# A change to a kernel

A Trainium2 kernel in raw Bass. Each change is traced through the code before it is run; then its result is given, and at the end why.

## The inputs

From the reference program:

~~~python
kernel_name = 'mk_macaron_d1_jaxref_r8_71fec9'
~~~

The reference program's inputs, by name, type and shape:

~~~text
L0_attn_x: float32 [4, 1024, 128]
L0_attn_norm1_scale: float32 [128]
L0_attn_norm2_scale: float32 [128]
L0_attn_Wq: float32 [128, 128]
L0_attn_bq: float32 [128]
L0_attn_Wk: float32 [128, 128]
L0_attn_bk: float32 [128]
L0_attn_Wv: float32 [128, 128]
L0_attn_bv: float32 [128]
L0_attn_Wg: float32 [128, 128]
L0_attn_bg: float32 [128]
L0_attn_Wo: float32 [128, 128]
L0_attn_bo: float32 [128]
L0_attn_router_W: float32 [128, 8]
L0_attn_router_b: float32 [8]
L0_attn_W1: float32 [8, 128, 512]
L0_attn_b1: float32 [8, 512]
L0_attn_W2: float32 [8, 512, 128]
L0_attn_b2: float32 [8, 128]
L0_ffn_router_w: float32 [16, 128]
L0_ffn_gate_up_w: float32 [16, 128, 256]
L0_ffn_down_w: float32 [16, 128, 128]
L0_ffn_shared_gate_w: float32 [256, 128]
L0_ffn_shared_up_w: float32 [256, 128]
L0_ffn_shared_down_w: float32 [128, 256]
~~~

## The kernel

This version passes the check below. Parts that the changes do not touch are left out, as marked.

~~~python
from contextlib import ExitStack
import numpy as np
import concourse.bass as bass
from concourse import mybir
P = 128
D = 128
BATCH = 4
SEQ_TILES = 8
TILES = BATCH * SEQ_TILES
TOKENS = TILES * P
LN_EPS = 1e-5
FFN_EXPERTS = 16
FFN_HID = 128
SHARED = 256
FFN_TILES = 2 * TOKENS // P + FFN_EXPERTS - 1
PAIRS = (FFN_TILES + 1) // 2
MOE_EXPERTS = 8
MOE_HID = 512
HID_CHUNKS = MOE_HID // P
CAPACITY = int(1.25 * (TOKENS / MOE_EXPERTS))
CAP_TILES = CAPACITY // P
MOE_TILES = MOE_EXPERTS * CAP_TILES
MOE_ROWS = MOE_TILES * P
assert CAP_TILES * P == CAPACITY
HEADS = 16
DK = D // HEADS
CHUNK = 64
# ... lines 28 to 33 stand in the diff
BF16 = mybir.dt.bfloat16
F16 = mybir.dt.float16
I32 = mybir.dt.int32
ALU = mybir.AluOpType
ACT = mybir.ActivationFunctionType
AX = mybir.AxisListType.X
# ... lines 40 to 46 stand in the diff
for _name, _width in CONST_WIDTHS.items():
    CONST_AT[_name] = (_at, _at + _width)
    _at += _width
CONST_COLS = _at
CONST_FIRST = CONST_AT["restart"][0]
ID_SHIFT = TOKENS // 2
FAR = float(2 ** 20)
def constants():
# ... lines 55 to 57 left out
    c["headmask"] = (p[:, None] // DK == np.arange(D)[None] // DK)
    c["headcol"] = (p[:, None] // DK == np.arange(HEADS)[None])
    c["ones"] = np.ones((P, FFN_EXPERTS))
    c["rev"] = np.tile(FFN_EXPERTS - np.arange(FFN_EXPERTS), (P, 1))
    c["restart"] = np.tile((np.arange(FFN_EXPERTS * TILES) % TILES) != 0, (P, 1))
# ... lines 63 to 68 stand in the diff
    cos = np.cos(angle).reshape(SEQ_TILES, P, half).transpose(1, 0, 2)
    sin = np.sin(angle).reshape(SEQ_TILES, P, half).transpose(1, 0, 2)
    c["cos"] = np.concatenate([cos, cos], -1).reshape(P, -1)
    c["sin"] = np.concatenate([sin, -sin], -1).reshape(P, -1)
    c["minus_half"] = np.full((P, 2 * BATCH), -0.5)
    c["with_eps"] = np.tile(np.repeat([0.0, LN_EPS], BATCH), (P, 1))
    return np.concatenate([c[n].astype(np.float32) for n in CONST_WIDTHS], axis=1)
def constants16():
    p = np.arange(P)
    token = P * np.arange(TILES)[None] + p[:, None]
    return np.concatenate([-1.0 * (p[:, None] >= p[None]), np.tile(np.repeat(p, SIDE), (P, 1)),
# ... lines 80 to 82 left out
class Linked:
    def __init__(self, eng, done):
        self.eng, self.done, self.n = eng, done, 0
    def __call__(self, ins):
        self.n += 1
        ins.then_inc(self.done, 1)
        self.eng.wait_ge(self.done, self.n)
class Scope:
    sems = []
    def __init__(self, nc, tag):
        self.nc, self.tag, self.stack = nc, tag, ExitStack()
    def __enter__(self):
        return self
    def __exit__(self, *a):
        self.stack.close()
    def sb(self, name, shape, dt=F32):
        return self.stack.enter_context(self.nc.sbuf_tensor(f"{self.tag}_{name}", shape, dt))
    def ps(self, name, shape=(P, 512), dt=F32):
        return self.stack.enter_context(self.nc.psum_tensor(f"{self.tag}_{name}", list(shape), dt))
    def sem(self, name):
        Scope.sems.append(self.nc.alloc_semaphore(f"{self.tag}_{name}"))
        return Scope.sems[-1]
def free_semaphores(nc):
    nc.clear_and_free_semaphores(Scope.sems)
    Scope.sems = []
# ... lines 108 to 154 left out
        last = nc.vector.bn_stats(stats[:, b, :], x[:, b, :])
    link(last)
    for b in range(BATCH):
        last = nc.vector.bn_aggr(mean_var[:, b, :], stats[:, b, :])
    last.then_inc(ready, 1)
def top_two(nc, link, values, rev, one_hots, tops, scratch):
    same, first = scratch
    shape = list(values.shape)
    by_row = lambda ap: ap.unsqueeze(len(shape) - 1).to_broadcast(shape)
    rank = rev
    while len(rank.shape) < len(shape):
        rank = rank.unsqueeze(1)
    rank = rank.to_broadcast(shape)
    for k in range(2):
        link(nc.vector.tensor_reduce(tops[k], values, axis=AX, op=ALU.max))
        link(nc.vector.tensor_tensor(same, values, by_row(tops[k]), ALU.is_equal))
        link(nc.vector.tensor_tensor(same, same, rank, ALU.mult))
        link(nc.vector.tensor_reduce(first, same, axis=AX, op=ALU.max))
# ... lines 173 to 176 left out
    def __init__(self, s, rows, back_slot, gates, depth=2):
        self.rows, self.back_slot, self.gates, self.depth = rows, back_slot, gates, depth
        self.got = [s.sb(f"back{k}", [P, 2, BATCH, D]) for k in range(depth)]
        self.arrived = [s.sem(f"back_arrived{k}") for k in range(depth)]
        self.started = 0
        self.used, self.half = s.sem("back_used"), s.sem("back_half")
# ... lines 183 to 205 left out
        self.gates, self.depth = gates, depth
        self.got = [s.sb(f"pair{k}", [P, 2, BATCH, D]) for k in range(depth)]
        self.arrived = [s.sem(f"pair_arrived{k}") for k in range(depth)]
        self.used, self.half = s.sem("pair_used"), s.sem("pair_half")
    def load(self, sp, j):
        if j >= self.depth:
            sp.wait_ge(self.used, j - self.depth + 1)
        sp.dma_start(self.got[j % self.depth][:].rearrange("p k b d -> p (k b) d"), self.steps[j]
                     ).then_inc(self.arrived[j % self.depth], 16)
# ... lines 215 to 223 left out
def shared_down_of(nc, core, hid, down_ps):
    for b in range(BATCH):
        for h in range(2):
            last = nc.tensor.matmul(down_ps[:, b * D:(b + 1) * D], hid[:, h, b * P:(b + 1) * P],
                                    core.shared_down[:, h, :], start=(h == 0), stop=(h == 1))
    return last
class SharedUnits:
    def __init__(self, s, gate, up):
        self.gate, self.up = gate, up
        self.gate_ps = [s.ps(f"gate_ps{k}") for k in range(2)]
        self.up_ps = [s.ps(f"up_ps{k}") for k in range(2)]
        self.gate_done, self.up_done, self.kept = s.sem("unit_gate_done"), s.sem("unit_up_done"), s.sem("unit_kept")
    def product(self, nc, pe, core, n, first):
        j, h = divmod(n, 2)
        if n - first >= 2:
            pe.wait_ge(self.kept, n - first - 1)
        nc.tensor.matmul(self.gate_ps[n % 2][:], core.shared_gate[:, h * P:(h + 1) * P], core.norm_t[:, j, :],
                         start=True, stop=True).then_inc(self.gate_done, 1)
        nc.tensor.matmul(self.up_ps[n % 2][:], core.shared_up[:, h * P:(h + 1) * P], core.norm_t[:, j, :],
                         start=True, stop=True).then_inc(self.up_done, 1)
    def keep(self, nc, act, n, first):
        act.wait_ge(self.gate_done, n - first + 1)
# ... lines 246 to 251 stand in the diff
    units_after = {S: (0, FRONT_UNITS)} if shared else {}
    ring = 3
    with Scope(nc, tag) as s, nc.Block(no_gpsimd_drain=True) as block:
        norm = [s.sb(f"norm{k}", [P, BATCH, D]) for k in range(ring)]
        stats = [s.sb(f"stats{k}", [P, BATCH, 6]) for k in range(2)]
        mean_var = [s.sb(f"mean_var{k}", [P, BATCH, 2]) for k in range(2)]
        var_eps, neg_mean = s.sb("var_eps", [P, BATCH]), s.sb("neg_mean", [P, BATCH])
        rstd = [s.sb(f"rstd{k}", [P, BATCH]) for k in range(2)]
        offset = [s.sb(f"offset{k}", [P, BATCH]) for k in range(2)]
        logits = s.sb("logits", [P, BATCH, S, FFN_EXPERTS])
        same = s.sb("same", [P, BATCH, S, FFN_EXPERTS])
        first = s.sb("first", [P, BATCH, S])
        t_ps = [s.ps(f"t{k}") for k in range(2)]
        logits_ps = [s.ps(f"logits_ps{k}") for k in range(2)]
        units = SharedUnits(s, *shared) if shared else None
        stats_ready, scale_ready, pool_step, vec_step = (s.sem(n) for n in ("stats_ready", "scale_ready", "pool_step", "vec_step"))
        norm_ready, turned, turn_copied, logits_done, logits_read = (
            s.sem(n) for n in ("norm_ready", "turned", "turn_copied", "logits_done", "logits_read"))
        stored = [s.sem(f"stored{k}") for k in range(ring)]
        back = PairRows(s, *combine, depth=4) if combine else None
        rows = core.norm_rows.rearrange("(b j p) d -> j p b d", p=P, j=S)
# ... lines 273 to 296 left out
                link(pool.tensor_tensor(rstd[j % 2][:], var_eps[:], core.c("minus_half")[:, 0:BATCH], ALU.pow))
# ... lines 298 to 310 left out
            def copy_turned(j):
                act.wait_ge(turned, j + 1)
                nc.scalar.activation(core.norm_t[:, j, :], t_ps[j % 2][:], ACT.Copy).then_inc(turn_copied, 1)
            def copy_logits(j):
                act.wait_ge(logits_done, j + 1)
                nc.scalar.activation(logits[:, :, j, :], logits_ps[j % 2][:, 0:BATCH * FFN_EXPERTS].rearrange("p (b e) -> p b e", b=BATCH),
                                     ACT.Copy).then_inc(logits_read, 1)
# ... lines 318 to 334 left out
            def measure(j):
                xj = core.x[:, :, j, :]
                vec.wait_ge(core.x_loaded[j], 16)
                if back:
                    back.add(nc, vec, xj, j)
                if j >= 2:
                    vec.wait_ge(scale_ready, j - 1)
                statistics(nc, link, vec, xj, stats[j % 2], mean_var[j % 2], stats_ready)
            def choose(begin, end):
                here = slice(begin, end)
                vec.wait_ge(logits_read, end)
                top_two(nc, link, logits[:, :, here, :], core.c("rev"),
                        [core.pick[k].rearrange("p (b j) e -> p b j e", b=BATCH)[:, :, here, :] for k in range(2)],
                        [core.tops[:, k, :].rearrange("p (b j) -> p b j", b=BATCH)[:, :, here] for k in range(2)],
                        (same[:, :, here, :], first[:, :, here]))
# ... lines 350 to 356 left out
            def turn(j):
                pe.wait_ge(norm_ready, j + 1)
                if j >= 2:
                    pe.wait_ge(turn_copied, j - 1)
                for b in range(BATCH):
                    last = nc.tensor.transpose(t_ps[j % 2][:, b * P:(b + 1) * P], norm[j % ring][:, b, :], core.c("ident"))
                last.then_inc(turned, 1)
# ... lines 364 to 380 left out
def rank(nc, core, tag, pick, experts, tiles, capacity=None, load=None, shared=None):
# ... lines 382 to 384 left out
    with Scope(nc, tag) as s, nc.Block(no_gpsimd_drain=True) as block:
        both = s.sb("both", [P, experts, TILES], F16)
        upto = s.sb("upto", [P, experts, TILES])
        place = s.sb("place", [P, experts, TILES])
        work = s.sb("work", [P, experts, TILES])
        used_tiles, ends, base = (s.sb(n, [P, experts]) for n in ("used_tiles", "ends", "base"))
        rounded = s.sb("rounded", [P, experts], I32)
        picked = [s.sb(f"picked{k}", [P, TILES, experts]) for k in range(2)]
        place_ready, picked_ready, pool_picked = s.sem("place_ready"), s.sem("picked_ready"), s.sem("pool_picked")
        slot = s.sb("slot", [P, 2, TILES])
        slot_int, hi_int, lo_int = (s.sb(n, [P, choices], I32) for n in ("slot_int", "hi_int", "lo_int"))
        hi16, lo16 = (s.sb(n, [P, choices], F16) for n in ("hi16", "lo16"))
        second, taken, beyond, target = (s.sb(n, [P, tiles]) for n in ("second", "taken", "beyond", "target"))
# ... lines 398 to 405 left out
        whose = s.sb("whose", [P, 1])
        tanh = s.sb("tanh", [P, 2, TILES])
        behind_ps, total_ps, token_ps, whose_ps = (s.ps(n) for n in ("behind_ps", "total_ps", "token_ps", "whose_ps"))
        second_ps = s.ps("second_ps") if capacity else None
        units = SharedUnits(s, *shared) if shared else None
        both_ready, counted, vec_step, hi_ready, hi_hot_ready, hot_ready, hot_used, tokens_done = (
            s.sem(n) for n in ("both_ready", "counted", "vec_step", "hi_ready", "hi_hot_ready", "hot_ready", "hot_used", "tokens_done"))
        whose_ready, whose_turned, tanh_done = (s.sem(n) for n in ("whose_ready", "whose_turned", "tanh_done"))
        by_expert = lambda ap: ap.rearrange("p t e -> p e t")
        flat = lambda ap: ap.rearrange("p e t -> p (e t)")
        @block.sync
        def _(sp):
            if load:
                load(sp)
        if capacity is None:
            @block.scalar
            def _(act):
                nc.scalar.activation(tanh[:], core.tops[:], ACT.Tanh, scale=0.5).then_inc(tanh_done, 1)
                for n in range(FRONT_UNITS, UNITS if shared else 0):
                    units.keep(nc, act, n, FRONT_UNITS)
        @block.gpsimd
        def _(pool):
            pool.wait_ge(place_ready, 1)
            pool.tensor_tensor(picked[1][:], pick[1], place[:].rearrange("p e t -> p t e"), ALU.mult).then_inc(pool_picked, 1)
# ... lines 430 to 445 left out
                link(nc.vector.tensor_tensor_scan(ends[:], core.c("ones")[:, 0:experts], used_tiles[:], 0.0, ALU.mult, ALU.add))
# ... lines 447 to 449 left out
                nc.vector.tensor_scalar(base[0:tiles, :], ends[0:tiles, :], core.c("part")[0:tiles, :], None,
                                        ALU.is_le, ALU.add, accum_out=whose[0:tiles, :]).then_inc(whose_ready, 1)
# ... lines 452 to 454 left out
                nc.vector.tensor_tensor(place[:], place[:], spread(core.c("expert_base"), TILES), ALU.add).then_inc(place_ready, 1)
# ... lines 456 to 493 left out
                link(nc.vector.scalar_tensor_tensor(taken[:], taken[:], 0.0, core.c("empty_row"), ALU.is_equal, ALU.mult))
# ... lines 495 to 508 left out
                nc.tensor.matmul(whose_ps[0:1, 0:tiles], whose[0:tiles, :], core.c("ident")[0:tiles, 0:tiles],
                                 start=True, stop=True).then_inc(whose_turned, 1)
# ... lines 511 to 522 left out
def ffn_experts(nc, core, tag, prepare=False, shared=None):
    ring = 4
    width = lambda pair: min(2, FFN_TILES - 2 * pair)
    with Scope(nc, tag) as s, nc.Block(no_gpsimd_drain=True) as block:
        rows = [s.sb(f"rows{k}", [P, 2, D]) for k in range(ring)]
        rows_t = [s.sb(f"rows_t{k}", [P, 2 * P]) for k in range(2)]
        gate = [s.sb(f"gate{k}", [P, 2, FFN_HID]) for k in range(2)]
        hid = [s.sb(f"hid{k}", [P, 2, FFN_HID]) for k in range(2)]
        hid_t = [s.sb(f"hid_t{k}", [P, 2 * P]) for k in range(2)]
        out = [s.sb(f"out{k}", [P, 2, D]) for k in range(2)]
        t_ps, down_ps = s.ps("t_ps"), s.ps("down_ps")
        gu_ps = [s.ps(f"gu_ps{k}", [P, 2, 2 * FFN_HID]) for k in range(2)]
        ht_ps = [s.ps(f"ht_ps{k}") for k in range(2)]
        out_ps = [s.ps(f"out_ps{k}") for k in range(2)]
        arrived = [s.sem(f"arrived{k}") for k in range(ring)]
        stored = [s.sem(f"stored{k}") for k in range(2)]
        turned, turn_copied, gu_done, silu_done, hid_ready = (
            s.sem(n) for n in ("turned", "turn_copied", "gu_done", "silu_done", "hid_ready"))
        hid_turned, hid_copied, out_done, out_copied = (
            s.sem(n) for n in ("hid_turned", "hid_copied", "out_done", "out_copied"))
# ... lines 543 to 753 left out
        def _(sp):
            load(sp)
            for j in range(S):
                sp.wait_ge(sig["r2_ready"], j + 1)
                sp.dma_start(rows[j], r2[j % 2][:]).then_inc(r2_stored[j % 2], 16)
            for k in range(2):
                sp.wait_ge(r2_stored[k], 16 * (S // 2))
# ... lines 761 to 998 left out
            def turn(what, j, src):
                ring.claim(pe, what, j)
                for b in range(BATCH):
                    last = nc.tensor.transpose(ring.bank(what, j)[:, b * P:(b + 1) * P], src(b), core.c("ident"))
                ring.fill(last, what, j)
# ... lines 1004 to 1088 left out
def moe_experts(nc, core, tag):
# ... lines 1090 to 1093 left out
    with Scope(nc, tag) as s, nc.Block(no_gpsimd_drain=True) as block:
# ... lines 1095 to 1137 left out
            def turn(e):
                for k, (lo, hi) in enumerate(parts):
                    pe.wait_ge(arrived[e % 2][k], 16 * (hi - lo) * (e // 2 + 1))
                    if e >= 1:
                        pe.wait_ge(turn_copied, 2 * (e - 1) + k + 1)
                    for t in range(lo, hi):
                        last = nc.tensor.transpose(t_ps[k][:, (t - lo) * P:(t - lo + 1) * P], rows[e % 2][:, t, :], core.c("ident"))
                    last.then_inc(turned, 1)
# ... lines 1146 to 1181 left out
        def _(vec):
            def copy_turned(e):
                for k, (lo, hi) in enumerate(parts):
                    vec.wait_ge(turned, 2 * e + k + 1)
                    if e >= 2 and k == 0:
                        vec.wait_ge(hid_done, len(units) * (e - 1))
                    nc.vector.tensor_scalar(rows_t[e % 2][:, lo * P:hi * P], t_ps[k][:, 0:(hi - lo) * P], core.norm2[:], None, ALU.mult
                                            ).then_inc(turn_copied, 1)
            copy_turned(0)
            for e in range(MOE_EXPERTS):
                nc.vector.tensor_tensor(core.x[:, :, e, :], core.x[:, :, e, :], core.a1[:, :, e, :], ALU.add)
                if e + 1 < MOE_EXPERTS:
                    copy_turned(e + 1)
                for k, (lo, hi) in enumerate(parts):
                    vec.wait_ge(out_done, 2 * e + k + 1)
                    if k == 0 and e >= 2:
# ... lines 1198 to 1270 stand in the diff
        return stack.enter_context(nc.sbuf_tensor(f"core_{name}", shape, dt))
    core.x = sb("x", [P, BATCH, SEQ_TILES, D])
    core.a1 = sb("a1", [P, BATCH, SEQ_TILES, D])
    core.norm_t = core.a1[:].rearrange("p b j d -> p (b j d)").rearrange("p (j n) -> p j n", j=SEQ_TILES)
    core.const = sb("const", [P, CONST_COLS])
# ... lines 1276 to 1300 left out
    core.logits = sb("logits", [P, TILES, MOE_EXPERTS])
    core.gates = sb("gates", [P, 2, TILES])
    core.moe_gates = sb("moe_gates", [P, 2, TILES])
    core.back_slot = sb("back_slot", [P, 2, TILES], I32)
# ... lines 1305 to 1316 stand in the diff
    sem = lambda name: stack.enter_context(nc.semaphore(f"core_{name}"))
    core.x_loaded = [sem(f"x_loaded{j}") for j in range(SEQ_TILES)]
    core.const_loaded, core.shared_loaded, core.rank_loaded = sem("const_loaded"), sem("shared_loaded"), sem("rank_loaded")
    core.experts_loaded, core.bias_loaded = sem("experts_loaded"), sem("bias_loaded")
    core.attention_loaded, core.moe_loaded = sem("attention_loaded"), sem("moe_loaded")
    core.out_stored = sem("out_stored")
def build(nc, w, x, out):
    Scope.sems = []
    with ExitStack() as stack:
        core = allocate(nc, stack)
        add_semaphores(nc, core, stack)
        ffn_back = (core.ffn_out_rows, core.back_slot, core.gates)
        moe_back = (core.moe_pairs, core.moe_gates)
        with Scope(nc, "phase1") as first:
            shared = (first.sb("shared_gates", [P, UNITS, BATCH * P]), core.shared_ups)
            ffn_front(nc, core, "front1", load=lambda sp: load_first(sp, core, w, x), shared=shared)
            rank(nc, core, "rank1", core.pick, FFN_EXPERTS, 2 * PAIRS, load=lambda sp: load_rest(sp, core, w), shared=shared)
            ffn_experts(nc, core, "ffn1", prepare=True, shared=shared)
        free_semaphores(nc)
# ... lines 1336 to 1345 stand in the diff
    w1="W1", b1="b1", w2="W2", b2="b2",
)
FFN_PLAIN = dict(gate_up="gate_up_w", down="down_w")
FFN_TURNED = dict(ffn_router="router_w", shared_gate="shared_gate_w", shared_up="shared_up_w", shared_down="shared_down_w")
# ... lines 1350 to 1372 left out
~~~

## The check

Each version is built for the chip and then run in the instruction-level simulator with its race detector on. The run must end, and the outputs must be finite and agree with the reference within bounds. A version can fail by a data race, a semaphore race, a deadlock, NaN or inf, wrong values, a read of memory that it has not written, or a refusal by the build. The simulator fills memory that was never written with NaN and refuses most reads of bytes that still belong to an earlier tile.

## Change 1, to the kernel above

~~~diff
--- before.py
+++ after.py
@@ -28,6 +28,8 @@
 HOT, SIDE = 16, 2
 FRONT_UNITS, UNITS = 4, 2 * SEQ_TILES
 ATTENTION_AHEAD = (3, 5, 5, 7, 8, 8, 8, 8)
+GROUPS = 2 * BATCH + 1
+ROW = D + 1
 BIAS_COLS = 5 * D + MOE_EXPERTS * D
 DEN_EPS = 1e-6
 F32 = mybir.dt.float32
@@ -40,7 +42,8 @@
 CONST_WIDTHS = dict(
     ident=P, rev=FFN_EXPERTS, minus_half=2 * BATCH, with_eps=2 * BATCH,
     restart=FFN_EXPERTS * TILES, part=1, ones=FFN_EXPERTS,
-    expert_base=MOE_EXPERTS, empty_row=MOE_TILES, headmask=D, headcol=HEADS, cos=SEQ_TILES * DK, sin=SEQ_TILES * DK,
+    expert_base=MOE_EXPERTS, empty_row=MOE_TILES,
+    lead=FFN_EXPERTS, expert_row=FFN_EXPERTS, restart9=FFN_EXPERTS * GROUPS, codes=2 * TILES, spare_row=2 * PAIRS, headmask=D, headcol=HEADS, cos=SEQ_TILES * DK, sin=SEQ_TILES * DK,
 )
 CONST_AT = {}
 _at = 0
@@ -63,6 +66,11 @@
     c["part"] = p[:, None]
     c["empty_row"] = 2 * TOKENS + P * np.arange(MOE_TILES)[None] + p[:, None] - ID_SHIFT
     c["expert_base"] = np.tile(CAPACITY * np.arange(MOE_EXPERTS), (P, 1))
+    c["lead"] = np.tile(TOKENS // P * np.arange(FFN_EXPERTS), (P, 1))
+    c["expert_row"] = np.tile(TOKENS * np.arange(FFN_EXPERTS), (P, 1))
+    c["restart9"] = np.tile((np.arange(FFN_EXPERTS * GROUPS) % GROUPS) != 0, (P, 1))
+    c["codes"] = P * np.arange(2 * TILES)[None] + p[:, None]
+    c["spare_row"] = 2 * TOKENS + P * np.arange(2 * PAIRS)[None] + p[:, None]
     half = DK // 2
     inv = (1.0 / 10000.0 ** (np.arange(half, dtype=np.float32) / half)).astype(np.float32)
     angle = (np.arange(SEQ_TILES * P, dtype=np.float32)[:, None] * inv[None]).astype(np.float32)
@@ -246,6 +254,9 @@
         nc.scalar.activation(self.gate[:, n, :], self.gate_ps[n % 2][:], ACT.Silu)
         act.wait_ge(self.up_done, n - first + 1)
         nc.scalar.activation(self.up[:, n, :], self.up_ps[n % 2][:], ACT.Copy).then_inc(self.kept, 1)
+def units_at(i):
+    first = 2 * max(i - 2, 0)
+    return first, (2 * (i - 1) if i >= 2 else first)
 def ffn_front(nc, core, tag, combine=None, load=None, shared=None):
     S = SEQ_TILES
     choices_after = {5: ((0, 4),), 7: ((4, 7), (7, 8))} if combine else {7: ((0, 3), (3, 6), (6, 8))}
@@ -1198,73 +1209,383 @@
                         vec.wait_ge(stored[e % 2], 16 * CAP_TILES * (e // 2))
                     nc.vector.tensor_copy(out[e % 2][:, lo:hi, :], out_ps[k][:, 0:(hi - lo) * D].rearrange("p (t d) -> p t d", d=D)
                                           ).then_inc(out_copied, 1)
-def ffn_last(nc, core, tag, combine, out):
+def front_scatter(nc, core, tag, combine, shared):
+    S = SEQ_TILES
+    ring = 3
+    tiles = 2 * PAIRS
+    with Scope(nc, tag) as s, nc.Block(no_gpsimd_drain=True) as block:
+        norm = [s.sb(f"norm{k}", [P, 2, BATCH, ROW]) for k in range(ring)]
+        stats = [s.sb(f"stats{k}", [P, BATCH, 6]) for k in range(2)]
+        mean_var = [s.sb(f"mean_var{k}", [P, BATCH, 2]) for k in range(2)]
+        var_eps = [s.sb(f"var_eps{k}", [P, BATCH]) for k in range(2)]
+        neg_mean = [s.sb(f"neg_mean{k}", [P, BATCH]) for k in range(2)]
+        rstd = [s.sb(f"rstd{k}", [P, BATCH]) for k in range(2)]
+        offset = [s.sb(f"offset{k}", [P, BATCH]) for k in range(2)]
+        logits = s.sb("logits", [P, BATCH, S, FFN_EXPERTS])
+        same = s.sb("same", [P, BATCH, FFN_EXPERTS])
+        first = s.sb("first", [P, BATCH])
+        picks = [s.sb(f"picks{k}", [P, FFN_EXPERTS, GROUPS], F16) for k in range(2)]
+        upto = [s.sb(f"upto{k}", [P, FFN_EXPERTS, GROUPS], F16) for k in range(2)]
+        chosen = s.sb("chosen", [P, 2 * BATCH, FFN_EXPERTS])
+        slot = s.sb("slot", [P, 2 * BATCH])
+        slot_int = s.sb("slot_int", [P, S, 2 * BATCH], I32)
+        tanh = s.sb("tanh", [P, 2, TILES])
+        count, used, ends, begin, ahead, left, inside, at = (
+            s.sb(n, [P, FFN_EXPERTS]) for n in ("count", "used", "ends", "begin", "ahead", "left", "inside", "at"))
+        rounded = s.sb("rounded", [P, FFN_EXPERTS], I32)
+        whose, block_of, filled = (s.sb(n, [P, 1]) for n in ("whose", "block_of", "filled"))
+        filled_wide = s.sb("filled_wide", [P, P])
+        t_ps = [s.ps(f"t{k}") for k in range(2)]
+        logits_ps, place_ps = s.ps("logits_ps"), s.ps("place_ps")
+        units = SharedUnits(s, *shared)
+        stats_ready, root_ready, scale_ready, vec_step = (s.sem(n) for n in ("stats_ready", "root_ready", "scale_ready", "vec_step"))
+        norm_ready, copied, turned, turn_copied, logits_done, logits_read = (
+            s.sem(n) for n in ("norm_ready", "copied", "turned", "turn_copied", "logits_done", "logits_read"))
+        picked, placed, place_read, slots_ready, tops_ready, tanh_done = (
+            s.sem(n) for n in ("picked", "placed", "place_read", "slots_ready", "tops_ready", "tanh_done"))
+        totals_done, table_ready, table_turned = (s.sem(n) for n in ("totals_done", "table_ready", "table_turned"))
+        scattered = [s.sem(f"scattered{k}") for k in range(ring)]
+        back = PairRows(s, *combine, depth=4)
+        @block.sync
+        def _(sp):
+            for j in range(back.depth):
+                back.load(sp, j)
+            for j in range(back.depth, S):
+                back.load(sp, j)
+        @block.gpsimd
+        def _(pool):
+            for i in range(S + 1):
+                if i < S:
+                    pool.wait_ge(stats_ready, i + 1)
+                    if i >= 2:
+                        pool.wait_ge(norm_ready, i - 1)
+                    pool.tensor_tensor(rstd[i % 2][:], var_eps[i % 2][:], core.c("minus_half")[:, 0:BATCH], ALU.pow).then_inc(root_ready, 1)
+                    pool.wait_ge(root_ready, i + 1)
+                    pool.tensor_tensor(offset[i % 2][:], neg_mean[i % 2][:], rstd[i % 2][:], ALU.mult).then_inc(scale_ready, 1)
+                j = i - 1
+                if j >= 0:
+                    pool.wait_ge(copied, j + 1)
+                    pool.wait_ge(slots_ready, j + 1)
+                    for k in range(2):
+                        for b in range(BATCH):
+                            g = k * BATCH + b
+                            pool.indirect_dma_start(
+                                out=core.expert_rows, out_offset=bass.IndirectOffsetOnAxis(ap=slot_int[:, j, g:g + 1], axis=0),
+                                in_=norm[j % ring][:, k, b, :], in_offset=None,
+                            ).then_inc(scattered[j % ring], 16)
+            for k in range(ring):
+                pool.wait_ge(scattered[k], 16 * 2 * BATCH * len(range(k, S, ring)))
+        @block.scalar
+        def _(act):
+            def normalise(j):
+                act.wait_ge(scale_ready, j + 1)
+                if j >= ring:
+                    act.wait_ge(turned, j - ring + 1)
+                    act.wait_ge(scattered[j % ring], 16 * 2 * BATCH * (j // ring))
+                for b in range(BATCH):
+                    last = nc.scalar.activation(norm[j % ring][:, 0, b, 0:D], core.x[:, b, j, :], ACT.Identity,
+                                                bias=offset[j % 2][:, b:b + 1], scale=rstd[j % 2][:, b:b + 1])
+                last.then_inc(norm_ready, 1)
+            def copy_turned(j):
+                act.wait_ge(turned, j + 1)
+                nc.scalar.activation(core.norm_t[:, j, :], t_ps[j % 2][:], ACT.Copy).then_inc(turn_copied, 1)
+            def second_copy(j):
+                act.wait_ge(norm_ready, j + 1)
+                nc.scalar.activation(norm[j % ring][:, 1, :, 0:D], norm[j % ring][:, 0, :, 0:D], ACT.Copy).then_inc(copied, 1)
+            def copy_logits(j):
+                act.wait_ge(logits_done, j + 1)
+                nc.scalar.activation(logits[:, :, j, :], logits_ps[:, 0:BATCH * FFN_EXPERTS].rearrange("p (b e) -> p b e", b=BATCH),
+                                     ACT.Copy).then_inc(logits_read, 1)
+            for i in range(S + 2):
+                if i < S:
+                    normalise(i)
+                    copy_turned(i)
+                if 0 <= i - 1 < S:
+                    copy_logits(i - 1)
+                if i < S:
+                    second_copy(i)
+                for n in range(*units_at(i)):
+                    units.keep(nc, act, n, 0)
+            act.wait_ge(tops_ready, 1)
+            nc.scalar.activation(tanh[:], core.tops[:], ACT.Tanh, scale=0.5).then_inc(tanh_done, 1)
+        @block.vector
+        def _(vec):
+            link = Linked(vec, vec_step)
+            def measure(j):
+                xj = core.x[:, :, j, :]
+                back.add(nc, vec, xj, j)
+                for b in range(BATCH):
+                    last = nc.vector.bn_stats(stats[j % 2][:, b, :], xj[:, b, :])
+                link(last)
+                for b in range(BATCH):
+                    last = nc.vector.bn_aggr(mean_var[j % 2][:, b, :], stats[j % 2][:, b, :])
+                link(last)
+                if j >= 2:
+                    vec.wait_ge(scale_ready, j - 1)
+                nc.vector.tensor_scalar(neg_mean[j % 2][:], mean_var[j % 2][:, :, 0], -1.0, None, ALU.mult)
+                nc.vector.tensor_scalar(var_eps[j % 2][:], mean_var[j % 2][:, :, 1], LN_EPS, None, ALU.add).then_inc(stats_ready, 1)
+            def choose(j):
+                mine = picks[j % 2]
+                lead = core.c("lead") if j == 0 else upto[(j - 1) % 2][:, :, GROUPS - 1]
+                nc.vector.tensor_copy(mine[:, :, 0], lead)
+                vec.wait_ge(logits_read, j + 1)
+                top_two(nc, link, logits[:, :, j, :], core.c("rev"),
+                        [mine[:, :, 1 + k * BATCH:1 + (k + 1) * BATCH].rearrange("p e b -> p b e") for k in range(2)],
+                        [core.tops[:, k, :].rearrange("p (b j) -> p b j", b=BATCH)[:, :, j] for k in range(2)],
+                        (same[:], first[:]))
+                flat = lambda ap: ap.rearrange("p e g -> p (e g)")
+                nc.vector.tensor_tensor_scan(flat(upto[j % 2][:]), core.c("restart9"), flat(mine[:]), 0.0, ALU.mult, ALU.add
+                                             ).then_inc(picked, 1)
+            def slots(j):
+                if j >= ring:
+                    vec.wait_ge(scattered[j % ring], 16 * 2 * BATCH * (j // ring))
+                codes = core.c("codes").rearrange("p (k b j) -> p k b j", k=2, b=BATCH)[:, :, :, j]
+                nc.vector.tensor_copy(norm[j % ring][:, :, :, D].bitcast(I32), codes)
+                vec.wait_ge(placed, j + 1)
+                by_group = lambda ap: ap.rearrange("p e g -> p g e")
+                place = place_ps[:, 0:FFN_EXPERTS * 2 * BATCH].rearrange("p (e g) -> p e g", e=FFN_EXPERTS)
+                nc.vector.tensor_tensor(chosen[:], by_group(place), by_group(picks[j % 2][:, :, 1:]), ALU.mult).then_inc(place_read, 1)
+                vec.wait_ge(place_read, j + 1)
+                link(nc.vector.tensor_reduce(slot[:], chosen[:], axis=AX, op=ALU.add))
+                nc.vector.tensor_copy(slot_int[:, j, :], slot[:]).then_inc(slots_ready, 1)
+                vec.wait_ge(slots_ready, j + 1)
+            def table():
+                rows = slice(0, tiles)
+                vec.wait_ge(totals_done, 1)
+                link(nc.vector.tensor_tensor(count[rows, :], place_ps[rows, 0:FFN_EXPERTS], core.c("expert_row")[rows, :], ALU.subtract))
+                link(nc.vector.tensor_scalar(rounded[rows, :], count[rows, :], float(P - 1), None, ALU.add))
+                link(nc.vector.tensor_single_scalar(rounded[rows, :], rounded[rows, :], 7, ALU.arith_shift_right))
+                link(nc.vector.tensor_copy(used[rows, :], rounded[rows, :]))
+                link(nc.vector.tensor_tensor_scan(ends[rows, :], core.c("ones")[rows, :], used[rows, :], 0.0, ALU.mult, ALU.add))
+                link(nc.vector.tensor_tensor(begin[rows, :], ends[rows, :], used[rows, :], ALU.subtract))
+                link(nc.vector.tensor_scalar(ahead[rows, :], begin[rows, :], core.c("part")[rows, :], -float(P), ALU.subtract, ALU.mult))
+                link(nc.vector.tensor_tensor(left[rows, :], count[rows, :], ahead[rows, :], ALU.subtract))
+                link(nc.vector.scalar_tensor_tensor(inside[rows, :], ahead[rows, :], 0.0, left[rows, :], ALU.is_ge, ALU.mult))
+                nc.vector.tensor_reduce(filled[rows, :], inside[rows, :], axis=AX, op=ALU.max)
+                link(nc.vector.tensor_tensor(at[rows, :], ahead[rows, :], core.c("expert_row")[rows, :], ALU.add))
+                link(nc.vector.scalar_tensor_tensor(at[rows, :], inside[rows, :], 0.0, at[rows, :], ALU.is_gt, ALU.mult))
+                link(nc.vector.tensor_reduce(block_of[rows, :], at[rows, :], axis=AX, op=ALU.add))
+                nc.vector.tensor_copy(filled_wide[rows, :], filled[rows, :].to_broadcast([tiles, P]))
+                nc.vector.tensor_scalar(begin[rows, :], ends[rows, :], core.c("part")[rows, :], None,
+                                        ALU.is_le, ALU.add, accum_out=whose[rows, :]).then_inc(table_ready, 1)
+                vec.wait_ge(table_turned, 1)
+                nc.vector.tensor_scalar(core.tile_block[:], t_ps[0][0:1, tiles:2 * tiles], 1.0 / P, None, ALU.mult)
+                nc.vector.tensor_scalar(core.expert_ids[:], t_ps[0][0:1, 0:tiles], float(FFN_EXPERTS - 1), None, ALU.min)
+                link(nc.vector.tensor_scalar(core.valid[:], t_ps[1][:, 0:tiles], core.c("part"), None, ALU.is_gt))
+                nc.vector.scalar_tensor_tensor(core.spare[:], core.valid[:], 0.0, core.c("spare_row"), ALU.is_equal, ALU.mult)
+                vec.wait_ge(tanh_done, 1)
+                nc.vector.tensor_scalar(core.gates[:], tanh[:], 0.25, 0.25, ALU.mult, ALU.add)
+            for i in range(S + 1):
+                if i < S:
+                    measure(i)
+                if i >= 1:
+                    choose(i - 1)
+                    slots(i - 1)
+            nc.vector.sem_inc(tops_ready, 1)
+            table()
+        @block.tensor
+        def _(pe):
+            def turn(j):
+                pe.wait_ge(norm_ready, j + 1)
+                if j >= 2:
+                    pe.wait_ge(turn_copied, j - 1)
+                for b in range(BATCH):
+                    last = nc.tensor.transpose(t_ps[j % 2][:, b * P:(b + 1) * P], norm[j % ring][:, 0, b, 0:D], core.c("ident"))
+                last.then_inc(turned, 1)
+            def route(j):
+                pe.wait_ge(turn_copied, j + 1)
+                if j >= 1:
+                    pe.wait_ge(logits_read, j)
+                for b in range(BATCH):
+                    last = nc.tensor.matmul(
+                        logits_ps[:, b * FFN_EXPERTS:(b + 1) * FFN_EXPERTS], core.norm_t[:, j, b * P:(b + 1) * P],
+                        core.ffn_router[:], start=True, stop=True)
+                last.then_inc(logits_done, 1)
+            def place(j):
+                pe.wait_ge(picked, j + 1)
+                if j >= 1:
+                    pe.wait_ge(place_read, j)
+                out = place_ps[:, 0:FFN_EXPERTS * 2 * BATCH].rearrange("p (e g) -> p e g", e=FFN_EXPERTS)
+                nc.tensor.matmul(out, core.ones16[:], upto[j % 2][:, :, 1:], start=True, stop=False)
+                nc.tensor.matmul(out, core.const16[:, 0:P], picks[j % 2][:, :, 1:], start=False, stop=True).then_inc(placed, 1)
+            for i in range(S + 2):
+                if i < S:
+                    turn(i)
+                    route(i)
+                lo, hi = units_at(i)
+                if hi > lo:
+                    units.product(nc, pe, core, lo, 0)
+                if 0 <= i - 1 < S:
+                    place(i - 1)
+                for n in range(lo + 1, hi):
+                    units.product(nc, pe, core, n, 0)
+                if i == S:
+                    pe.wait_ge(place_read, S)
+                    nc.tensor.matmul(place_ps[0:tiles, 0:FFN_EXPERTS], core.ones16[:, 0:tiles], upto[(S - 1) % 2][:, :, GROUPS - 1],
+                                     start=True, stop=True).then_inc(totals_done, 1)
+            pe.wait_ge(table_ready, 1)
+            pe.wait_ge(turn_copied, S)
+            ident = core.c("ident")[0:tiles, 0:tiles]
+            nc.tensor.matmul(t_ps[0][0:1, 0:tiles], whose[0:tiles, :], ident, start=True, stop=True)
+            nc.tensor.matmul(t_ps[0][0:1, tiles:2 * tiles], block_of[0:tiles, :], ident, start=True, stop=True)
+            nc.tensor.matmul(t_ps[1][:, 0:tiles], filled_wide[0:tiles, :], ident, start=True, stop=True).then_inc(table_turned, 1)
+def ffn_scatter(nc, core, tag, shared):
+    ring, deep = 5, 4
+    width = lambda pair: min(2, FFN_TILES - 2 * pair)
+    with Scope(nc, tag) as s, nc.Block(no_gpsimd_drain=True) as block:
+        rows = [s.sb(f"rows{k}", [P, 2, ROW]) for k in range(ring)]
+        rows_t = [s.sb(f"rows_t{k}", [P, 2 * P]) for k in range(2)]
+        gate = [s.sb(f"gate{k}", [P, 2, FFN_HID]) for k in range(2)]
+        hid = [s.sb(f"hid{k}", [P, 2, FFN_HID]) for k in range(2)]
+        hid_t = [s.sb(f"hid_t{k}", [P, 2 * P]) for k in range(2)]
+        out = [s.sb(f"out{k}", [P, 2, D]) for k in range(deep)]
+        code = s.sb("code", [P, 2 * PAIRS])
+        target = s.sb("target", [P, 2 * PAIRS], I32)
+        t_ps, down_ps = s.ps("t_ps"), s.ps("down_ps")
+        gu_ps = [s.ps(f"gu_ps{k}", [P, 2, 2 * FFN_HID]) for k in range(2)]
+        ht_ps = [s.ps(f"ht_ps{k}") for k in range(2)]
+        out_ps = [s.ps(f"out_ps{k}") for k in range(2)]
+        arrived = [s.sem(f"arrived{k}") for k in range(ring)]
+        stored = [s.sem(f"stored{k}") for k in range(deep)]
+        turned, turn_copied, gu_done, silu_done, hid_ready = (
+            s.sem(n) for n in ("turned", "turn_copied", "gu_done", "silu_done", "hid_ready"))
+        hid_turned, hid_copied, out_done, out_copied, code_read, target_ready = (
+            s.sem(n) for n in ("hid_turned", "hid_copied", "out_done", "out_copied", "code_read", "target_ready"))
+        shared_ready, shared_done, x_updated = s.sem("shared_ready"), s.sem("shared_done"), s.sem("x_updated")
+        landed = lambda i: 32 * (i // ring) + 16 * width(i)
+        @block.sync
+        def _(sp):
+            for i in range(PAIRS):
+                if i >= ring:
+                    sp.wait_ge(turned, i - ring + 1)
+                    sp.wait_ge(code_read, i - ring + 1)
+                for h in range(width(i)):
+                    n = sp.value_load(core.tile_block[0:1, 2 * i + h:2 * i + h + 1], min_val=0, max_val=FFN_EXPERTS * TILES - 1)
+                    sp.dma_start(rows[i % ring][:, h, :], core.expert_rows[bass.ds(n * P, P), :]).then_inc(arrived[i % ring], 16)
+        @block.gpsimd
+        def _(pool):
+            for q in range(PAIRS):
+                pool.wait_ge(target_ready, q + 1)
+                pool.wait_ge(out_copied, q + 1)
+                for h in range(width(q)):
+                    n = 2 * q + h
+                    pool.indirect_dma_start(
+                        out=core.ffn_pairs, out_offset=bass.IndirectOffsetOnAxis(ap=target[:, n:n + 1], axis=0),
+                        in_=out[q % deep][:, h, :], in_offset=None,
+                    ).then_inc(stored[q % deep], 16)
+            for k in range(deep):
+                pool.wait_ge(stored[k], 16 * sum(width(q) for q in range(k, PAIRS, deep)))
+        @block.tensor
+        def _(pe):
+            expert = {}
+            for i in range(PAIRS + 3):
+                if i < PAIRS:
+                    pe.wait_ge(arrived[i % ring], landed(i))
+                    if i >= 1:
+                        pe.wait_ge(turn_copied, i)
+                    for h in range(width(i)):
+                        last = nc.tensor.transpose(t_ps[:, h * P:(h + 1) * P], rows[i % ring][:, h, 0:D], core.c("ident"))
+                    last.then_inc(turned, 1)
+                q = i - 1
+                if 0 <= q < PAIRS:
+                    for h in range(width(q)):
+                        expert[2 * q + h] = pe.value_load(
+                            core.expert_ids[0:1, 2 * q + h:2 * q + h + 1], min_val=0, max_val=FFN_EXPERTS - 1)
+                    pe.wait_ge(turn_copied, q + 1)
+                    for h in range(width(q)):
+                        last = nc.tensor.matmul(gu_ps[q % 2][:, h, :], rows_t[q % 2][:, h * P:(h + 1) * P],
+                                                core.gate_up[:, expert[2 * q + h], :], start=True, stop=True)
+                    last.then_inc(gu_done, 1)
+                q = i - 2
+                if 0 <= q < PAIRS:
+                    pe.wait_ge(hid_ready, q + 1)
+                    for h in range(width(q)):
+                        last = nc.tensor.transpose(ht_ps[q % 2][:, h * P:(h + 1) * P], hid[q % 2][:, h, :], core.c("ident"))
+                    last.then_inc(hid_turned, 1)
+                q = i - 3
+                if 0 <= q < PAIRS:
+                    pe.wait_ge(hid_copied, q + 1)
+                    if q >= 2:
+                        pe.wait_ge(out_copied, q - 1)
+                    for h in range(width(q)):
+                        last = nc.tensor.matmul(out_ps[q % 2][:, h * P:(h + 1) * P], hid_t[q % 2][:, h * P:(h + 1) * P],
+                                                core.down[:, expert.pop(2 * q + h), :], start=True, stop=True)
+                    last.then_inc(out_done, 1)
+                if i % 4 == 3 and i // 4 < SEQ_TILES:
+                    j = i // 4
+                    pe.wait_ge(shared_ready, j + 1)
+                    if j >= 1:
+                        pe.wait_ge(x_updated, j)
+                    shared_down_of(nc, core, shared[0][:, 2 * j:2 * j + 2, :], down_ps).then_inc(shared_done, 1)
+        @block.scalar
+        def _(act):
+            for i in range(PAIRS + 3):
+                if i < PAIRS:
+                    act.wait_ge(turned, i + 1)
+                    if i >= 2:
+                        act.wait_ge(gu_done, i - 1)
+                    nc.scalar.activation(rows_t[i % 2][:, 0:width(i) * P], t_ps[:, 0:width(i) * P], ACT.Copy).then_inc(turn_copied, 1)
+                q = i - 1
+                if 0 <= q < PAIRS:
+                    act.wait_ge(gu_done, q + 1)
+                    if q >= 2:
+                        act.wait_ge(hid_ready, q - 1)
+                    nc.scalar.activation(gate[q % 2][:, 0:width(q), :], gu_ps[q % 2][:, 0:width(q), 0:FFN_HID], ACT.Silu).then_inc(silu_done, 1)
+                q = i - 3
+                if 0 <= q < PAIRS:
+                    act.wait_ge(out_done, q + 1)
+                    if q >= deep:
+                        act.wait_ge(stored[q % deep], 32 * (q // deep))
+                    nc.scalar.activation(out[q % deep][:, 0:width(q), :], out_ps[q % 2][:, 0:width(q) * P].rearrange("p (h d) -> p h d", d=D),
+                                         ACT.Copy).then_inc(out_copied, 1)
+        @block.vector
+        def _(vec):
+            for i in range(PAIRS + 2):
+                q = i - 1
+                if 0 <= q < PAIRS:
+                    vec.wait_ge(silu_done, q + 1)
+                    if q >= 2:
+                        vec.wait_ge(hid_turned, q - 1)
+                    nc.vector.tensor_tensor(hid[q % 2][:, 0:width(q), :], gate[q % 2][:, 0:width(q), :],
+                                            gu_ps[q % 2][:, 0:width(q), FFN_HID:], ALU.mult).then_inc(hid_ready, 1)
+                    vec.wait_ge(arrived[q % ring], landed(q))
+                    here = slice(2 * q, 2 * q + width(q))
+                    nc.vector.tensor_tensor(code[:, here], rows[q % ring][:, 0:width(q), D].bitcast(I32), core.valid[:, here], ALU.mult
+                                            ).then_inc(code_read, 1)
+                    vec.wait_ge(code_read, q + 1)
+                    nc.vector.tensor_tensor(target[:, here], code[:, here], core.spare[:, here], ALU.add).then_inc(target_ready, 1)
+                q = i - 2
+                if 0 <= q < PAIRS:
+                    vec.wait_ge(hid_turned, q + 1)
+                    if q >= 2:
+                        vec.wait_ge(out_done, q - 1)
+                    nc.vector.tensor_copy(hid_t[q % 2][:, 0:width(q) * P], ht_ps[q % 2][:, 0:width(q) * P]).then_inc(hid_copied, 1)
+                if i % 4 == 1 and i // 4 < SEQ_TILES:
+                    both = [part[:, i // 4 * 2:i // 4 * 2 + 2, :] for part in shared]
+                    nc.vector.tensor_tensor(both[0], both[0], both[1], ALU.mult).then_inc(shared_ready, 1)
+                if i % 4 == 0 and 1 <= i // 4 <= SEQ_TILES:
+                    j = i // 4 - 1
+                    vec.wait_ge(shared_done, j + 1)
+                    xj = core.x[:, :, j, :]
+                    nc.vector.scalar_tensor_tensor(xj, down_ps[:].rearrange("p (b d) -> p b d", d=D), 0.5, xj, ALU.mult, ALU.add
+                                                   ).then_inc(x_updated, 1)
+def last_sum(nc, core, tag, combine, out):
     out_steps = out.rearrange("b (j p) d -> j p b d", p=P)
     with Scope(nc, tag) as s, nc.Block(no_gpsimd_drain=True) as block:
-        back = Returned(s, *combine)
-        gate = s.sb("gate", [P, 2, BATCH * P])
-        hid = [s.sb(f"hid{k}", [P, 2, BATCH * P]) for k in range(2)]
-        gate_ps = [s.ps(f"gate_ps{k}") for k in range(2)]
-        up_ps = [s.ps(f"up_ps{k}") for k in range(2)]
-        down_ps = [s.ps(f"down_ps{k}") for k in range(2)]
-        gate_done, up_done, silu_done, hid_ready, down_done, shared_added = (
-            s.sem(n) for n in ("gate_done", "up_done", "silu_done", "hid_ready", "down_done", "shared_added"))
+        back = PairRows(s, *combine, depth=SEQ_TILES)
         out_stored = core.out_stored
-        @block.gpsimd
-        def _(pool):
-            back.gather_until(pool, 2 * BATCH * SEQ_TILES)
-        @block.scalar
-        def _(act):
-            for j in range(SEQ_TILES):
-                for h in range(2):
-                    act.wait_ge(gate_done, 2 * j + h + 1)
-                    if j >= 1:
-                        act.wait_ge(hid_ready, 2 * (j - 1) + h + 1)
-                    nc.scalar.activation(gate[:, h, :], gate_ps[h][:], ACT.Silu).then_inc(silu_done, 1)
-        @block.vector
-        def _(vec):
-            def hidden(j):
-                for h in range(2):
-                    vec.wait_ge(silu_done, 2 * j + h + 1)
-                    vec.wait_ge(up_done, 2 * j + h + 1)
-                    if h == 0 and j >= 2:
-                        vec.wait_ge(down_done, j - 1)
-                    nc.vector.tensor_tensor(hid[j % 2][:, h, :], gate[:, h, :], up_ps[h][:], ALU.mult).then_inc(hid_ready, 1)
-            hidden(0)
-            for j in range(SEQ_TILES):
-                if j + 1 < SEQ_TILES:
-                    hidden(j + 1)
-                xj = core.x[:, :, j, :]
-                vec.wait_ge(down_done, j + 1)
-                nc.vector.scalar_tensor_tensor(
-                    xj, down_ps[j % 2][:].rearrange("p (b d) -> p b d", d=D), 0.5, xj, ALU.mult, ALU.add
-                ).then_inc(shared_added, 1)
-                vec.wait_ge(shared_added, j + 1)
-                back.add(nc, vec, xj, j)
-        @block.tensor
-        def _(pe):
-            for i in range(SEQ_TILES + 1):
-                for h in range(2 if i < SEQ_TILES else 0):
-                    if i >= 1:
-                        pe.wait_ge(silu_done, 2 * (i - 1) + h + 1)
-                    nc.tensor.matmul(gate_ps[h][:], core.shared_gate[:, h * P:(h + 1) * P], core.norm_t[:, i, :],
-                                     start=True, stop=True).then_inc(gate_done, 1)
-                    if i >= 1:
-                        pe.wait_ge(hid_ready, 2 * (i - 1) + h + 1)
-                    nc.tensor.matmul(up_ps[h][:], core.shared_up[:, h * P:(h + 1) * P], core.norm_t[:, i, :],
-                                     start=True, stop=True).then_inc(up_done, 1)
-                q = i - 1
-                if q >= 0:
-                    pe.wait_ge(hid_ready, 2 * q + 2)
-                    if q >= 2:
-                        pe.wait_ge(shared_added, q - 1)
-                    shared_down_of(nc, core, hid[q % 2], down_ps[q % 2]).then_inc(down_done, 1)
         @block.sync
         def _(sp):
+            for j in range(SEQ_TILES):
+                back.load(sp, j)
             for j in range(SEQ_TILES):
                 sp.wait_ge(back.used, j + 1)
                 sp.dma_start(out_steps[j], core.x[:, :, j, :]).then_inc(out_stored, 16)
             sp.wait_ge(out_stored, 16 * SEQ_TILES)
+        @block.vector
+        def _(vec):
+            for j in range(SEQ_TILES):
+                back.add(nc, vec, core.x[:, :, j, :], j)
 def allocate(nc, stack):
     core = Core()
     def sb(name, shape, dt=F32):
@@ -1305,12 +1626,16 @@
     core.gather_id = sb("gather_id", [P, 2 * PAIRS], I32)
     core.scatter_id = sb("scatter_id", [P, MOE_TILES], I32)
     core.expert_ids = sb("expert_ids", [1, 2 * PAIRS], I32)
+    core.tile_block = sb("tile_block", [1, 2 * PAIRS], I32)
+    core.valid, core.spare = sb("valid", [P, 2 * PAIRS]), sb("spare", [P, 2 * PAIRS])
     core.pick = [core.pick_all[:, k, :].rearrange("p (t e) -> p t e", e=FFN_EXPERTS) for k in range(2)]
     core.moe_pick = [core.pick_all[:, k, 0:TILES * MOE_EXPERTS].rearrange("p (t e) -> p t e", e=MOE_EXPERTS) for k in range(2)]
     core.c = lambda name: core.const[:, CONST_AT[name][0]:CONST_AT[name][1]]
     core.norm_rows = nc.dram_tensor("norm_rows", [TOKENS, D], F32, kind="Internal").ap()
     core.ffn_out_rows = nc.dram_tensor("ffn_out_rows", [FFN_TILES * P, D], F32, kind="Internal").ap()
     core.moe_rows = nc.dram_tensor("moe_rows", [TOKENS, D], F32, kind="Internal").ap()
+    core.expert_rows = nc.dram_tensor("expert_rows", [FFN_EXPERTS * TOKENS, ROW], F32, kind="Internal").ap()
+    core.ffn_pairs = nc.dram_tensor("ffn_pairs", [2 * TOKENS + 2 * PAIRS * P, D], F32, kind="Internal").ap()
     core.moe_pairs = nc.dram_tensor("moe_pairs", [2 * TOKENS + MOE_ROWS, D], F32, kind="Internal").ap()
     return core
 def add_semaphores(nc, core, stack):
@@ -1336,10 +1661,11 @@
         attention(nc, core, "attn", ffn_back, load=lambda sp: load_moe(sp, core, w))
         rank(nc, core, "rank2", core.moe_pick, MOE_EXPERTS, MOE_TILES, CAPACITY)
         moe_experts(nc, core, "moe")
-        ffn_front(nc, core, "front3", moe_back)
-        rank(nc, core, "rank3", core.pick, FFN_EXPERTS, 2 * PAIRS)
-        ffn_experts(nc, core, "ffn3")
-        ffn_last(nc, core, "last", ffn_back, out)
+        with Scope(nc, "phase3") as third:
+            shared = (third.sb("shared_gates", [P, UNITS, BATCH * P]), core.shared_ups)
+            front_scatter(nc, core, "front3", moe_back, shared)
+            ffn_scatter(nc, core, "ffn3", shared)
+        last_sum(nc, core, "last", (core.ffn_pairs, core.gates), out)
 PLAIN = dict(
     wq="Wq", wk="Wk", wv="Wv", wg="Wg", wo="Wo", bq="bq", bk="bk", bv="bv", bg="bg", bo="bo",
     norm1="norm1_scale", norm2="norm2_scale", moe_router="router_W", router_bias="router_b",
~~~

### Trace

1. Hunks in order.
- Constants: `GROUPS = 9`, `ROW = 129`; new columns `lead`, `expert_row`, `restart9`, `codes`, `spare_row`.
- `units_at(i)`: the range of shared units at step i.
- `ffn_last` is removed with its semaphores. `front_scatter`, `ffn_scatter` and `last_sum` are added, each with its own buffers, PSUM tensors and semaphores.
- `allocate`: SBUF `tile_block`, `valid`, `spare`; DRAM `expert_rows` [65536, 129] and `ffn_pairs`.
- `build`: phase 3 calls the new functions, with a `shared_gates` buffer [128, 16, 512] fp32.
Numbers: TILES = 32, TOKENS = 4096, FFN_TILES = 64 + 15 = 79, PAIRS = 40, `tiles` = 80, S = 8.

2. Space. `front_scatter` PSUM: `t_ps` 2, `logits_ps` 1, `place_ps` 1, `SharedUnits` 4, total 8 banks. `ffn_scatter`: 1 + 1 + 2 + 2 + 2 = 8, with `gu_ps` at 2 × 256 fp32 = 2 KiB each. Both fit exactly. The SBUF total cannot be formed, since most of `allocate` is left out. `free_semaphores` appears only after phase 1, and the full semaphore count depends on left-out lines.

3. Coverage of `units_at`. i = 0, 1 give (0, 0), i = 2 gives (0, 2), i = 3 gives (2, 4), i = 9 gives (14, 16). The loops run i = 0..9, so units 0..15 each appear once. Unit n reads `norm_t[:, n // 2]`; at step i that is j = i − 2, already covered by `route`'s `pe.wait_ge(turn_copied, j + 1)`. PSUM reuse is held by `pe.wait_ge(self.kept, n - first - 1)`.

4. Can the front pipeline deadlock? Step 0: `measure(0)` raises `stats_ready`, pool raises `scale_ready`, `normalise(0)`, `turn(0)`, `copy_turned(0)`, `route(0)`. `route(1)` waits `logits_read >= 1`, raised by `copy_logits(0)` in ACT step 1, after `copy_turned(1)`, which needs only `turn(1)`; that precedes `route(1)`. `normalise(1)` needs pool step 1's scale, issued before pool waits on `slots_ready`. `normalise(3)` waits `scattered[0] >= 128`, eight DMAs issued in pool step 1, which need `slots(0)` and `place(0)` in PE step 1. Every wait points backwards. Final counts: ring slot 0 holds j = 0, 3, 6, so 384; slot 2 holds j = 2, 5, so 256; these match `len(range(k, S, ring))`.

5. Is the code column of `norm` ordered? `slots(j)` writes `norm[j % ring][:, :, :, D]` after `vec.wait_ge(scattered[j % ring], 128 * (j // ring))`. The scatter reading it waits `slots_ready >= j + 1`, attached to a later vector instruction, with vector waits between. ACT writes only columns `0:D`, so those bytes are disjoint.

6. Is `mine[:, :, 0]` safe in `choose`? For j ≥ 1 it reads `upto[(j-1) % 2]`, written by the scan that raises `picked`; `slots(j-1)` waited `placed >= j`, which follows `picked >= j`. The overwrite of `picks[j % 2]` against `place(j-2)` is covered by the same wait. The final one-hot write inside `top_two` and whether it is linked before the scan are left out.

7. `tops_ready`. After the loop stands `nc.vector.sem_inc(tops_ready, 1)`, and ACT then reads `core.tops`. The Trainium skill, "PSUM — Partial Sum Buffer", warns that a sequencer-side increment is no completion signal. The last writes of `tops` are `link(nc.vector.tensor_reduce(tops[k], ...))`, and the vector queue has waited for them before reaching the increment. That link closes this access.

8. `table()`, same-engine neighbours. The chain from `count` to `inside` is linked line by line. `filled` is written unlinked, yet three linked instructions follow before `tensor_copy(filled_wide, filled...)` reads it. `filled_wide` is written unlinked directly before the instruction raising `table_ready`; PE reads it after that wait. The tail writes `tile_block`, `expert_ids`, `spare`, `gates` are read only in later blocks. PE's writes to `t_ps[0]` and `t_ps[1]` wait `turn_copied >= S`, and both banks are read after `table_turned`.

9. Table arithmetic. The scan restarts at group 0 with `lead`, 32·e per partition, and the ones-matmul sums 128 partitions to 4096·e, equal to `expert_row`. In F16 the running values stay at most 480 + 16 or so, exact. `count[e]` is the number of rows of expert e. For tile t, `ahead = (t − begin)·128`, `left = count − ahead`, `filled` is the maximum of `inside`, `block_of = ahead + 4096·e`, and `tile_block = block_of / 128`. An unused tile gets block 0 and `valid` 0.

10. Who writes `expert_rows` before it is read? The only writer is the scatter: 8 steps × 8 DMAs × 128 rows = 8192 rows of 65536, packed from 4096·e upward, `count[e]` rows each. The reader is `sp.dma_start(rows[i % ring][:, h, :], core.expert_rows[bass.ds(n * P, P), :])`, always a full 128 rows. The last tile of expert e has only `count[e] mod 128` written rows unless the count is a multiple of 128. With 16 experts and counts near 512, partial tiles are all but certain; `valid` exists for this case. No printed line clears the tensor, a new `Internal` DRAM tensor. So the load reads rows never written. The first such tile is the last tile of expert 0, around t = 4, pair 2.

11. Following those rows. The unwritten rows hold the NaN fill. Unchecked, they would land in `rows`, be transposed by PE, copied, and go through the matmuls as NaN partitions of `gu_ps` and `out_ps`. The code column read as I32 is finite and multiplied by `valid` = 0, so `target` is the `spare` row, at 8192 and above. The NaN rows would thus land in the spare part of `ffn_pairs`, while `last_sum` needs 8192 pair rows; the `PairRows` view is left out. The output may stay clean, but the read of unwritten DRAM happens regardless of schedule.

12. Rest of `ffn_scatter`. `landed(i)`: i = 0 gives 32, i = 5 gives 64, i = 39 gives 32·7 + 16 = 240 for slot 4, matching seven full pairs plus one tile. `gu_ps[q % 2]` reuse has no direct wait, but PE step q waited `hid_ready >= q − 1` before the matmul in step q + 1. ACT's Silu and the vector multiply on that bank are ordered by `silu_done`. `ht_ps` reuse follows `hid_copied >= q − 1` waited one step earlier. `out` reuse waits `stored >= 32 * (q // deep)`. `sp` performs 79 `value_load` calls; whether registers suffice, the Trainium skill does not say.

13. Weighing. No deadlock or unordered access was established from the printed lines; the unlinked writes in steps 6 and 8 remain possible race reports that would come earlier. The build risks, semaphores, SBUF and registers, cannot be settled. The one fault certain on every schedule is step 10: the full-tile load from `core.expert_rows` covers rows no instruction wrote. The forecast is a failure at that load as a read of unwritten memory, with NaN on the way as the next likeliest report.

Verdict before the run: it reads memory that it has not written, or goes out of bounds (chance of passing: 17 in 100).

### Result

The version produced NaN or inf.

~~~text
NonfiniteError: expert_rows has 1161 nan elements, 7.03125%
~~~

## Trying a fix

Step 10 found it. The `expert_rows` load covers 128 × 129 = 16512 elements; 1161 = 9 × 129 NaN elements, or 7.03125%, are nine unwritten rows. The patch clears the whole tensor before any scatter, since the row counts depend on the data.

~~~diff
--- before.py
+++ after.py
@@ -1570,4 +1570,19 @@
                     nc.vector.scalar_tensor_tensor(xj, down_ps[:].rearrange("p (b d) -> p b d", d=D), 0.5, xj, ALU.mult, ALU.add
                                                    ).then_inc(x_updated, 1)
+def clear_rows(nc, core, tag):
+    per, step = FFN_EXPERTS * TOKENS // P, 16
+    flat = core.expert_rows.rearrange("(p n) d -> p (n d)", p=P)
+    with Scope(nc, tag) as s, nc.Block(no_gpsimd_drain=True) as block:
+        zero = s.sb("zero", [P, step * ROW])
+        zeroed, cleared = s.sem("zeroed"), s.sem("cleared")
+        @block.vector
+        def _(vec):
+            nc.vector.memset(zero[:], 0.0).then_inc(zeroed, 1)
+        @block.sync
+        def _(sp):
+            sp.wait_ge(zeroed, 1)
+            for n in range(0, per, step):
+                sp.dma_start(flat[:, n * ROW:(n + step) * ROW], zero[:]).then_inc(cleared, 16)
+            sp.wait_ge(cleared, 16 * (per // step))
 def last_sum(nc, core, tag, combine, out):
     out_steps = out.rearrange("b (j p) d -> j p b d", p=P)
@@ -1651,4 +1666,5 @@
         core = allocate(nc, stack)
         add_semaphores(nc, core, stack)
+        clear_rows(nc, core, "clear")
         ffn_back = (core.ffn_out_rows, core.back_slot, core.gates)
         moe_back = (core.moe_pairs, core.moe_gates)
~~~

32 DMAs of 16 rows per partition cover all 65536 rows, and the full count of 512 is awaited before the first phase. Partial tiles then hold zeros, which `valid` sends to spare rows. The 8256-byte tile is released before phase 1 allocates, and the two semaphores are freed after it. The main risk is a race or wrong value in `ffn_scatter` or `last_sum` that the early stop hid. Chance of passing: 66 in 100.

The patched version passed the check.

The run confirms that `expert_rows` no longer yields NaN and that no second fault stood behind it; nothing was run on a chip. The patch cures the fault: `clear_rows` writes all 65536 rows before any load. The clearing fills a block of its own ahead of phase 1, though only rows past each expert's count need zeros. `front_scatter` could hold the clearing instead, with a pool wait before the first scatter; that form was not run.

## Why change 1 failed

The rule comes from the check: memory never written holds NaN, and a DMA that reads it stops the run. A mask applied after the load, as `valid` is, comes too late to excuse the read.

Before the change, phase 3 used `norm_rows`, which has one row per token and no per-expert region with a partly filled last tile. Its rows were likely gathered by index; those lines are left out.

On a chip, `valid` sends the rows past the count to `spare` targets. The Trainium skill ("TensorE: Matmul & The Clock Gate") gives a transpose as a product with the identity. Whether a stale NaN in one row would spread to others there was not run.

The trace in hindsight. Step 10 decided it, by the right cause. The unwritten rows were reported as NaN, which step 13 ranked second.

Step 1 is false in giving `last_sum` PSUM tensors of its own: its code makes none.

Step 9 is false in "at most 480 + 16 or so": a partition holds 8 × 4 = 32 tokens, so the bound is 480 + 32 = 512, still exact.

Guesses: "around t = 4, pair 2" in step 10, which the message does not confirm, and step 11's confinement of NaN to its own rows. Steps 2, 6 and 11 rested on left-out lines.

The build doubts of steps 2 and 12 are settled, as the patched version was built and passed. The unlinked writes of step 8 remain in it and drew no report. Step 13 also calls the one-hot write of step 6 unlinked, which no printed line shows; it drew no report either.

To carry over. Where a change writes a data-dependent number of rows into memory that nothing else fills and reads them back in tiles of a fixed size, check who writes the rows between the count and the tile's end; a mask applied after the load does not cover the load itself.
